# Reordering the fused shared-FFN and attention step on the PE, Vector and Pool queues, and moving the attention padding memsets to Pool

A Trainium2 kernel in raw Bass, reviewed for correctness before it was run.

## The reference

~~~python
import numpy as np
import jax
import jax.numpy as jnp
def _softmax(x, axis=-1):
    return jax.nn.softmax(x, axis=axis)
def _gelu(x):
    return jax.nn.gelu(x, approximate=True)
def _silu(x):
    return jax.nn.silu(x)
def _sigmoid(x):
    return jax.nn.sigmoid(x)
def _layernorm(x, axis=-1, eps=1e-05):
    m = jnp.mean(x, axis=axis, keepdims=True)
    v = jnp.var(x, axis=axis, keepdims=True)
    return (x - m) / jnp.sqrt(v + eps)
def _scatter_add(tgt, idx, src, axis=0):
    return tgt.at[idx].add(src)
def _segment_sum(src, seg, n):
    return jax.ops.segment_sum(src, seg, n)
kernel_name = 'mk_macaron_d1_jaxref_r4_16e6c2'
def setup_inputs(seed: int=0):
    np.random.seed(seed)
    _w = jnp.asarray
    def _L0_attn_setup():
        import jax, jax.numpy as jnp
        import numpy as np
        B, T, C = (4, 1024, 256)
        H = 16
        LS = 64
        EPS = 1e-06
        def rmsnorm(x, w):
            xf = x.astype(jnp.float32)
            y = xf * jax.lax.rsqrt(jnp.mean(xf * xf, axis=-1, keepdims=True) + EPS)
            return y.astype(x.dtype) * w
        key = jax.random.key(seed)
        k1, k2, k3 = jax.random.split(key, 3)
        x = jax.random.normal(k1, (B, T, C), dtype=jnp.float32)
        w_qkv = jax.random.normal(k2, (C, 3 * C), dtype=jnp.float32) * (1.0 / np.sqrt(C))
        ln_w = jnp.ones((C,), dtype=jnp.float32)
        w_proj = jax.random.normal(k3, (C, C), dtype=jnp.float32) * (1.0 / np.sqrt(C))
        return {'x': x, 'w_qkv': w_qkv, 'ln_w': ln_w, 'w_proj': w_proj}
    _L0_attn_in = _L0_attn_setup()
    def _L0_ffn_setup():
        import jax, jax.numpy as jnp
        import numpy as np
        B, S, H = (4, 512, 256)
        E, K = (8, 2)
        I_R, I_S = (4 * H, 8 * H)
        CAP_FACTOR = 1.25
        SCALE = 1.0
        key = jax.random.key(seed)
        ks = jax.random.split(key, 9)
        std = 0.02
        return {'x': jax.random.normal(ks[0], (B, S, H), jnp.float32), 'router_w': std * jax.random.normal(ks[1], (E, H), jnp.float32), 'rg': std * jax.random.normal(ks[2], (E, H, I_R), jnp.float32), 'ru': std * jax.random.normal(ks[3], (E, H, I_R), jnp.float32), 'rd': std * jax.random.normal(ks[4], (E, I_R, H), jnp.float32), 'sg': std * jax.random.normal(ks[5], (H, I_S), jnp.float32), 'su': std * jax.random.normal(ks[6], (H, I_S), jnp.float32), 'sd': std * jax.random.normal(ks[7], (I_S, H), jnp.float32)}
    _L0_ffn_in = _L0_ffn_setup()
    _d = {'L0_attn_x': _L0_attn_in['x'], 'L0_attn_w_qkv': _L0_attn_in['w_qkv'], 'L0_attn_ln_w': _L0_attn_in['ln_w'], 'L0_attn_w_proj': _L0_attn_in['w_proj'], 'L0_ffn_router_w': _L0_ffn_in['router_w'], 'L0_ffn_rg': _L0_ffn_in['rg'], 'L0_ffn_ru': _L0_ffn_in['ru'], 'L0_ffn_rd': _L0_ffn_in['rd'], 'L0_ffn_sg': _L0_ffn_in['sg'], 'L0_ffn_su': _L0_ffn_in['su'], 'L0_ffn_sd': _L0_ffn_in['sd']}
    _x0 = _d['L0_attn_x']
    _d['L0_attn_x'] = jax.random.normal(jax.random.fold_in(jax.random.key(seed), 1), (2, 2048, 256), dtype=_x0.dtype)
    del _x0
    return _d
def reference(L0_attn_x, L0_attn_w_qkv, L0_attn_ln_w, L0_attn_w_proj, L0_ffn_router_w, L0_ffn_rg, L0_ffn_ru, L0_ffn_rd, L0_ffn_sg, L0_ffn_su, L0_ffn_sd):
    def _L0_attn_ref(x, w_qkv, ln_w, w_proj):
        import jax, jax.numpy as jnp
        import numpy as np
        B, T, C = (4, 1024, 256)
        H = 16
        LS = 64
        EPS = 1e-06
        def rmsnorm(x, w):
            xf = x.astype(jnp.float32)
            y = xf * jax.lax.rsqrt(jnp.mean(xf * xf, axis=-1, keepdims=True) + EPS)
            return y.astype(x.dtype) * w
        Bx, Tx, Cx = x.shape
        ng = Tx // LS
        hd = Cx // H
        xg = x.reshape(Bx, ng, LS, Cx)
        qkv = jnp.einsum('bglc,cd->bgld', xg, w_qkv)
        q, k, v = jnp.split(qkv, 3, axis=-1)
        q = rmsnorm(q, ln_w)
        k = rmsnorm(k, ln_w)
        q = q.reshape(Bx, ng, LS, H, hd).transpose(0, 1, 3, 2, 4)
        k = k.reshape(Bx, ng, LS, H, hd).transpose(0, 1, 3, 2, 4)
        v = v.reshape(Bx, ng, LS, H, hd).transpose(0, 1, 3, 2, 4)
        scale = 1.0 / np.sqrt(hd)
        att = jnp.einsum('bghqd,bghkd->bghqk', q, k) * scale
        causal = jnp.tril(jnp.ones((LS, LS), dtype=bool))
        att = jnp.where(causal, att, -jnp.finfo(att.dtype).max)
        att = jax.nn.softmax(att, axis=-1)
        y = jnp.einsum('bghqk,bghkd->bghqd', att, v)
        y = y.transpose(0, 1, 3, 2, 4).reshape(Bx, Tx, Cx)
        return jnp.einsum('btc,cd->btd', y, w_proj)
    def _L0_ffn_ref(x, router_w, rg, ru, rd, sg, su, sd):
        import jax, jax.numpy as jnp
        import numpy as np
        B, S, H = (4, 512, 256)
        E, K = (8, 2)
        I_R, I_S = (4 * H, 8 * H)
        CAP_FACTOR = 1.25
        SCALE = 1.0
        b, s, h = x.shape
        T = b * s
        capacity = max(int(CAP_FACTOR * T / E), 1)
        xf = x.reshape(T, h)
        eps = jnp.finfo(x.dtype).eps
        xn = xf * jax.lax.rsqrt(jnp.mean(xf * xf, axis=-1, keepdims=True) + eps)
        logits = xn @ router_w.T
        probs = jax.nn.softmax(logits, axis=-1)
        topk_p, topk_i = jax.lax.top_k(probs, K)
        rw = topk_p / jnp.sum(topk_p, axis=-1, keepdims=True)
        one_hot = jax.nn.one_hot(topk_i, E, dtype=x.dtype)
        mask = one_hot.sum(1)
        wdense = (one_hot * rw[..., None]).sum(1)
        sel = mask.T.astype(bool)
        order = jnp.argsort(~sel, axis=1, stable=True)
        dispatch = order[:, :capacity]
        count = sel.sum(axis=1)
        valid = (jnp.arange(capacity)[None, :] < count[:, None]).astype(x.dtype)
        xg = xf[dispatch]
        gate = jax.nn.silu(jnp.einsum('ech,ehi->eci', xg, rg))
        up = jnp.einsum('ech,ehi->eci', xg, ru)
        eout = jnp.einsum('eci,eih->ech', gate * up, rd)
        w = jnp.take_along_axis(wdense.T, dispatch, axis=1)
        contrib = eout * (w * valid)[..., None]
        routed = jnp.zeros_like(xf).at[dispatch.reshape(-1)].add(contrib.reshape(-1, h))
        shared = jax.nn.silu(x @ sg) * (x @ su) @ sd
        return shared + SCALE * routed.reshape(b, s, h)
    x = L0_attn_x
    x = x + 0.5 * _L0_ffn_ref(_layernorm(x, axis=-1), L0_ffn_router_w, L0_ffn_rg, L0_ffn_ru, L0_ffn_rd, L0_ffn_sg, L0_ffn_su, L0_ffn_sd)
    x = x + _L0_attn_ref(_layernorm(x, axis=-1), L0_attn_w_qkv, L0_attn_ln_w, L0_attn_w_proj)
    x = x + 0.5 * _L0_ffn_ref(_layernorm(x, axis=-1), L0_ffn_router_w, L0_ffn_rg, L0_ffn_ru, L0_ffn_rd, L0_ffn_sg, L0_ffn_su, L0_ffn_sd)
    return x
_drawn_inputs = setup_inputs
def setup_inputs(seed=0):
    import zlib
    import numpy as np
    out = dict(_drawn_inputs(seed))
    spreads = {'L0_attn_ln_w': (1.0, 0.2)}
    factors = {'L0_ffn_router_w': 3.758, 'L0_ffn_rg': 3.293, 'L0_ffn_ru': 3.254, 'L0_ffn_rd': 3.248}
    for name, (base, spread) in spreads.items():
        noise = np.random.default_rng([zlib.crc32(name.encode()), seed]).standard_normal(out[name].shape)
        drawn = base * np.exp(spread * noise) if base else spread * noise
        out[name] = jnp.asarray(drawn.astype(out[name].dtype))
    for name, factor in factors.items():
        out[name] = (out[name] * factor).astype(out[name].dtype)
    return out
~~~

## The kernel before

This version passed the check below.

Parts that the change does not touch are left out, as marked.

~~~python
import math
from contextlib import ExitStack
import concourse.bass as bass
from concourse import mybir
F32 = mybir.dt.float32
F32R = mybir.dt.float32r
I32 = mybir.dt.int32
ALU = mybir.AluOpType
ACT = mybir.ActivationFunctionType
AX = mybir.AxisListType.X
P = 128
LN_EPS = 1e-5
RMS_EPS = 1e-6
ROUTER_EPS = 2.0 ** -23
FAR = 1.0e6
GROUP = 64
HD = 16
def wait(eng, semaphore, value):
    if value > 0:
        eng.wait_ge(semaphore, value)
def program(nc, x_in, w_qkv, ln_w, w_proj, router_w, rg, ru, rd, sg, su, sd, out):
    B, S, C = x_in.shape
    T = B * S
    E = router_w.shape[0]
    I = rg.shape[2]
    SU = sg.shape[1] // I
    TOPK = 2
    CAP = int(1.25 * T / E)
    KC = C // P
    NCH = I // P
    NT = T // P
    BT = 512 // P
    NB = T // 512
    SB = 512
    EBLOCK = (3 * P, CAP - 3 * P)
    ETILES = (EBLOCK[0] // P, EBLOCK[1] // P)
    MAXT = max(ETILES)
    NEB = 2 * E
    NH = C // HD
    assert C == 256 and KC == 2 and I == 1024 and SU == 2 and NCH == 8 and EBLOCK == (384, 256) and NB == 8
    PIECE = 2 * KC * P + C
    HALF_PIECE = PIECE // 2
    ROW = C + 1 + E
    UNITS = SU + E
    FB = SU * NB + NEB
    VDEEP = 3
    QKROWS = 64 + 3 * HD
    MAXSLOT = E * CAP - 1
    x_rows = x_in.rearrange("b s c -> (b s) c").rearrange("(t p) c -> p t c", p=P)
    out_rows = out.rearrange("b s c -> (b s) c").rearrange("(t p) c -> p t c", p=P)
    with ExitStack() as ctx:
        def dram(name, shape, dt):
            return nc.dram_tensor(name, shape, dt, kind="Internal").ap()
        def sb(name, shape, dt, on=ctx):
            return on.enter_context(nc.sbuf_tensor(name, shape, dt))
        def psum(name, shape):
            return ctx.enter_context(nc.psum_tensor(name, shape, F32))
        def sem(name):
            return ctx.enter_context(nc.semaphore(name))
# ... lines 60 to 177 left out
        W = [w0, w1]
        first_in = [sm["first_in0"], sm["first_in1"], sm["first_in2"]]
        FIRST_COUNT = [48, 48, 80]
# ... lines 181 to 190 left out
        PH = {"s0": 0, "e": NB, "s1": NB + NEB}
        LEN = {"s0": NB, "e": NEB, "s1": NB}
# ... lines 193 to 196 left out
        BEHIND = 2
# ... lines 198 to 201 left out
        STEPS_OF = [{k: block_steps(k) for k in range(NB)} for f in range(2)]
# ... lines 203 to 210 left out
        XR_AT = {(NB - 1, 6): 0, (NB - 1, 7): 1}
        ROW_AT = {4: 0, 6: 1}
        PIECE_AT = [{(b, 6): b for b in range(NB)},
# ... lines 214 to 234 left out
        POOL_CONSTS = 12
# ... lines 236 to 247 left out
        HALF = 8
        XB = NEB // 2
        SADD = (16 * ETILES[0], 16 * ETILES[1])
        FSTEPS = (NB + BEHIND) * NCH // 2
        LAG = {"stats": 4, "z": 5, "keys": 6, "probs": 7, "out": 8}
# ... lines 253 to 258 left out
        FUSED = (chunk(0, "s1", 0, 0), chunk(1, "s0", BEHIND, 0))
# ... lines 260 to 277 left out
        def _(pe):
            def split_product(dst, pairs, n):
# ... lines 280 to 284 left out
                return last
            def gate(n, z, c, buf, ncol):
                w = W[buf]
                wait(pe, sm["silu_done"], bank_before(n) + 1)
                split_product(gate_p[bank_of(n)][:, 0:ncol],
                              [(w[:, 0, c, k * P:(k + 1) * P], w[:, 1, c, k * P:(k + 1) * P],
                                zh[:, z, k, 0:ncol], zl[:, z, k, 0:ncol]) for k in range(KC)], KC).then_inc(sm["gate_full"], 1)
            def up(n, z, c, buf, ncol):
                w = W[buf]
                wait(pe, sm["h_done"], bank_before(n) + 1)
# ... lines 295 to 298 left out
            def out_free(f, phase, b):
# ... lines 300 to 305 left out
                else:
                    prev = before(phase, b)
                    wait(pe, sm["shared_added"], shared_count(f, *prev) if prev else 2 * NB * f)
            def down(n, c, buf, out, tiles):
                wait_hl(pe, n)
                w = W[buf][:, :, c, 2 * KC * P:PIECE]
# ... lines 312 to 319 left out
                last.then_inc(sm["down_done"], 1)
            def down_of(f, phase, b, c):
                buf = buf_of(f, unit_of(phase, b))
                if phase == "e":
# ... lines 324 to 367 left out
            def loaded(f, phase, b, c):
                if b == 0 or (phase == "e" and b % 2 == 0):
                    pe.wait_ge(sm["wl_done"], piece_of(f, unit_of(phase, b), c) + 1)
            def chunk_before(f, phase, b, c):
                if c:
                    return f, phase, b, c - 1
# ... lines 374 to 405 left out
            def z_transpose(t):
# ... lines 407 to 411 left out
                last.then_inc(sm["a_t"], 1)
            def y_transpose(t):
                pe.wait_ge(sm["a_yn"], t + 1)
                for k in range(KC):
                    last = pe.transpose(quad[:, 1, k * P:(k + 1) * P], y_s[:, k * P:(k + 1) * P], ident[:, :])
                last.then_inc(sm["a_yt"], 1)
            def project(t):
                pe.wait_ge(sm["a_yl"], t + 1)
                split_product(quad[:, 1, C:2 * C], [(yh[:, k, :], yl[:, k, :], aw[:, 0, k, 3 * C:4 * C], aw[:, 1, k, 3 * C:4 * C])
                                                    for k in range(KC)], KC).then_inc(sm["a_x"], 1)
            def qkv(t, out):
                pe.wait_ge(sm["a_zl"], t + 1)
                wait(pe, sm["a_vl"], t)
                for dst, c0, c1, done in ((quad[:, 0, :], 0, 2 * C, "a_qk"), (quad[:, 1, 0:C], 2 * C, 3 * C, "a_v")):
                    if c0 and out is not None:
                        pe.wait_ge(sm["a_o"], out + 1)
                    split_product(dst, [(azh[:, k, :], azl[:, k, :], aw[:, 0, k, c0:c1], aw[:, 1, k, c0:c1])
                                        for k in range(KC)], KC).then_inc(sm[done], 1)
            def pair_transposes(src, rows, done):
# ... lines 431 to 433 left out
                last.then_inc(sm[done], 1)
            def scores(t, z, out):
                pe.wait_ge(sm["a_qe"], t + 1)
                pe.wait_ge(sm["a_ke0"], t + 1)
                pe.wait_ge(sm["a_ke1"], t + 1)
                if z is not None:
                    pe.wait_ge(sm["a_qn"], z + 1)
                    pe.wait_ge(sm["a_vl"], z + 1)
                if out is not None:
                    pe.wait_ge(sm["a_o"], out + 1)
                for j in range(NH // 2):
                    o = (j % 4) * P
                    for g, rows in ((1, P), (0, GROUP + 2)):
                        own = slice(GROUP * g, GROUP * g + GROUP)
                        last = pe.matmul(quad[0:rows, j // 4, o:o + P].rearrange("p (r c) -> p r c", r=2), q_t[:, j, g, 0:rows],
                                         k_t[:, j, :, own], start=(g == 1), stop=True, skip_group_check=(g == 0))
                last.then_inc(sm["a_s"], 1)
            def values(t, keys, out):
                pe.wait_ge(sm["a_pl"], t + 1)
# ... lines 453 to 455 left out
                if out is not None:
                    pe.wait_ge(sm["a_o"], out + 1)
                q = t % VDEEP
                for j in range(NH // 2):
# ... lines 460 to 463 left out
            def fused_step(s):
                f, phase, b, c = fused_chunk(s)
                z, keys, probs, out = (tile_at(s, stage) for stage in ("z", "keys", "probs", "out"))
                buf = buf_of(f, unit_of(phase, b))
                n = chunk(f, phase, b, c)
                pf, pb = prep_block(f, phase, b)
                uses = [u for (uf, *key), u in use.items() if uf == 1 and key[0] in "TRM" and key[1] != "e"
                        and (STEPS_OF[1][key[-1]]["M" if key[0] == "M" else key[0]] < (pb, c))]
                if uses:
                    pe.wait_ge(sm["misc_free"], max(uses) + 1)
                if c == 0:
                    ready(f, phase, b)
                if keys is not None:
                    pe.wait_ge(sm["a_qlo"], keys + 1)
                    wait(pe, sm["a_pl"], keys - 1)
                    pair_transposes(qcat, QKROWS, "a_qt")
                if z is not None:
                    if out is not None:
                        pe.wait_ge(sm["a_ysum"], out + 1)
                    z_transpose(z)
                if out is not None:
                    y_transpose(out)
                loaded(f, phase, b, c)
                gate(n, b % 2, c, buf, SB)
                if out is not None:
                    project(out)
                if keys is not None:
                    pe.wait_ge(sm["a_qe"], keys + 1)
                    pair_transposes(kcat, QKROWS, "a_kt")
                if z is not None:
                    qkv(z, out)
                down_of(*chunk_before(f, phase, b, c))
                if probs is not None:
                    pe.wait_ge(sm["a_exp"], probs + 1)
                    wait(pe, sm["a_pl"], probs)
                    if keys is not None:
                        pe.wait_ge(sm["a_ke0"], keys + 1)
                        pe.wait_ge(sm["a_ke1"], keys + 1)
                    pair_transposes(p_s, P, "a_pt")
                up(n, b % 2, c, buf, SB)
                if keys is not None:
                    scores(keys, z, out)
                loaded(f, phase, b, c + 1)
                gate(n + 1, b % 2, c + 1, buf, SB)
                if any(block_at(pf, step, pb, c) is not None for step in ("T", "R", "M")):
                    wait(pe, sm["a_pl"], probs + 1 if probs is not None else upto(s, -LAG["probs"]))
                    prep(pf, pb, c)
                up(n + 1, b % 2, c + 1, buf, SB)
                if probs is not None:
                    values(probs, keys, out)
                if c == 0:
                    out_free(f, phase, b)
                down_of(f, phase, b, c)
                prep(pf, pb, c + 1)
            def fused():
                for s in range(FSTEPS):
                    if s == LAG["z"]:
                        pe.wait_ge(sm["aw_l"], 1)
                        pe.wait_ge(sm["eo_done"], NEB)
                    fused_step(s)
                pe.wait_ge(sm["a_o"], NT)
            pe.wait_ge(sm["pool_const"], POOL_CONSTS)
            prep_transposes(0, 0)
# ... lines 527 to 536 left out
        def _(act):
# ... lines 538 to 550 left out
            def piece_high(f, u, j):
# ... lines 552 to 557 left out
                else:
                    act.wait_ge(sm["a_o"], NT)
                nc.scalar.copy(W[buf_of(f, u)][:, 0, j, :], stage[:, j % 2, :]).then_inc(sm["wh_done"], 1)
            def half_high(f, b, c):
# ... lines 562 to 603 left out
            def queries(t, g):
                own = slice(GROUP * g, GROUP * g + GROUP)
                act.wait_ge(sm["a_qt"], t + 1)
                wait(act, sm["a_s"], t)
                last = nc.scalar.copy(q_t[0:QKROWS, :, g, own], pairs[0:QKROWS, :, own])
                if g:
# ... lines 610 to 619 left out
            def twin(t):
                act.wait_ge(sm["a_qn"], t + 1)
                wait(act, sm["a_kt"], t)
                for dst, q, apart in ((qcat, 0, HD), (kcat, 1, 2 * HD)):
                    twice = dst[:, :, 0:2 * apart].rearrange("p h (n d) -> p h n d", d=apart)[:, :, :, 0:HD]
                    last = nc.scalar.copy(high(twice), heads(qk[:, q, :]).unsqueeze(2).broadcast_to([P, NH, 2, HD]))
                last.then_inc(sm["a_qc"], 1)
            def fused_step(s):
# ... lines 628 to 634 left out
                if out is not None:
                    act.wait_ge(sm["a_yt"], out + 1)
                    wait(act, sm["a_x"], out)
                    nc.scalar.copy(yh[:, :, :], chunks(quad[:, 1, 0:C])).then_inc(sm["a_yh"], 1)
                if z is not None:
                    act.wait_ge(sm["a_t"], z + 1)
                    wait(act, sm["a_v"], z)
                    nc.scalar.copy(azh[:, :, :], chunks(quad[:, 0, 0:C])).then_inc(sm["a_zh"], 1)
                if keys is not None:
                    queries(keys, 1)
                silu(n, SB)
                if keys is not None:
                    act.wait_ge(sm["a_kt"], keys + 1)
                    wait(act, sm["a_s"], keys)
                    nc.scalar.copy(k_t[0:64, :, 0, :], pairs[0:64]).then_inc(sm["a_ke0"], 1)
                if z is not None:
                    act.wait_ge(sm["a_qk"], z + 1)
                    wait(act, sm["a_qke"], z)
                    wait(act, sm["a_qlo"], z)
                    for j in range(2):
                        nc.scalar.activation(qk[:, j, :], quad[:, 0, j * C:(j + 1) * C], ACT.Square,
                                             accum_out=ssq[:, j:j + 1]).then_inc(sm["a_sq"], 1)
                    values_high(z)
                if probs is not None:
                    act.wait_ge(sm["a_pt"], probs + 1)
                    wait(act, sm["a_y"], probs)
                    nc.scalar.copy(ph[:, :, :], pairs).then_inc(sm["a_ph"], 1)
                h_high(n, SB)
                if z is not None:
# ... lines 664 to 669 left out
                if keys is not None:
                    act.wait_ge(sm["a_sub0"], keys + 1)
                    act.wait_ge(sm["a_sub1"], keys + 1)
                    nc.scalar.activation(p_s[:, :, :], p_s[:, :, :], ACT.Exp, scale=float(HD) ** -0.5).then_inc(sm["a_exp"], 1)
                prep(pf, pb, c + 1)
                if 0 <= refill < NCH:
                    piece_high(1, 0, refill + 1)
            def fused():
                for s in range(FSTEPS):
# ... lines 679 to 681 left out
                    if s == LAG["z"]:
                        act.wait_ge(sm["a_pad"], 9)
                        act.wait_ge(sm["a_const"], 1)
                    fused_step(s)
# ... lines 686 to 698 left out
        def _(dve):
# ... lines 700 to 722 left out
            def ln_var1(f, b):
# ... lines 724 to 726 left out
                v.tensor_scalar(var[:, :], lnv2[:, :], 1.0 / C, None, ALU.mult)
                v.tensor_scalar(both[:, 0, :], lnv2[:, :], 1.0 / C, LN_EPS, ALU.mult, ALU.add).then_inc(sm["ln_v"], 1)
                dve.wait_ge(sm["ln_v"], n)
                v.reciprocal(rec[:, :], both[:, 0, :]).then_inc(sm["ln_r"], 1)
                dve.wait_ge(sm["ln_r"], n)
                v.tensor_tensor(msq[:, :], var[:, :], rec[:, :], ALU.mult).then_inc(sm["ln_m"], 1)
                dve.wait_ge(sm["ln_m"], n)
                v.tensor_scalar(both[:, 1, :], msq[:, :], ROUTER_EPS, None, ALU.add).then_inc(sm["ln_var"], 1)
            def ln_rows(f, b):
                dve.wait_ge(sm["ln_rstd"], NB * f + b + 1)
# ... lines 737 to 757 left out
            def logits(f, b):
                dve.wait_ge(sm["misc_full"], use[(f, "R", "s0", b)] + 1)
                both = misc[:, 0, 0:2 * BT * E].rearrange("p (t a e) -> p t e a", a=2, e=E)
                v.tensor_reduce(lg[:, :, :], both, AX, ALU.add).then_inc(sm["misc_free"], 1)
            def add_shared(f, phase, b):
                dve.wait_ge(sm["down_done"], NCH * (blk(f, phase, b) + 1))
# ... lines 764 to 766 left out
                v.scalar_tensor_tensor(out=xs, in0=out_p.rearrange("p a b -> p (a b)"), scalar=0.5, in1=xs,
                                       op0=ALU.mult, op1=ALU.add).then_inc(sm["shared_added"], 1)
            def expert_row(f, b, j):
                par, q = b % 2, b % 4
# ... lines 771 to 803 left out
            TT, TS = v.tensor_tensor, v.tensor_scalar
# ... lines 805 to 820 left out
            def route2(f, k):
# ... lines 822 to 824 left out
                else:
                    v.memset(mask[:, :, 0].bitcast(F32), 0.0)
                TT(lexp[:, par, :], dl[:, :], rstd[:, par, 1, :], ALU.mult).then_inc(sm["rt_gap"], 1)
                then(TT(mask[:, :, 1:BT + 1].rearrange("p e t -> p t e"), oh[:, par, 0, :, :], oh[:, par, 1, :, :], ALU.add))
                v.tensor_tensor_scan(cum[:, :, :].rearrange("p e t -> p (e t)"), seg[:, :, :].rearrange("p e t -> p (e t)"),
                                     mask[:, :, :].rearrange("p e t -> p (e t)").bitcast(F32), 0.0, ALU.mult, ALU.add).then_inc(sm["rt_mask"], 1)
                dve.wait_ge(sm["rt_mask"], NB * f + k + 1)
            def route3(f, k):
                dve.wait_ge(sm["misc_full"], use[(f, "M", k)] + 1)
                at = misc[:, 0, 0:BT * E].rearrange("p (e t) -> p t e", t=BT)
                then(TS(over[:, :, :], at, float(CAP), FAR, ALU.is_ge, ALU.mult))
                TT(pos[:, :, :], over[:, :, :], at, ALU.add).then_inc(sm["misc_free"], 1)
            def route_slots(f, k):
                dve.wait_ge(sm["misc_free"], use[(f, "M", k)] + 1)
# ... lines 839 to 844 left out
            def route4(f, k):
# ... lines 846 to 853 left out
                v.tensor_copy(zn[:, par, :, C], tok[:, BT * k:BT * k + BT])
                TT(zn[:, par, :, C + 1:ROW], spick[:, 0, :, :], spick[:, 1, :, :], ALU.add).then_inc(sm["rt_rows"], 1)
            def h_product(n, ncol):
                dve.wait_ge(sm["silu_done"], n + 1)
                dve.wait_ge(sm["up_full"], n + 1)
                if in_fused(n - 2):
                    wait_hl(dve, n - 2)
                v.tensor_tensor(h_s[:, n % 2, 0:ncol], up_p[bank_of(n)][:, 0:ncol], sg_s[:, n % 2, 0:ncol], ALU.mult).then_inc(sm["h_done"], 1)
            def h_low(n, ncol):
                dve.wait_ge(sm["hh_done"], n + 1)
# ... lines 864 to 902 left out
                        elif phase == "e":
                            if b and 1 <= c <= ETILES[1 - b % 2]:
                                expert_row(f, b - 1, c - 1)
                            if c in ROW_AT and b < NEB - 1:
                                row_low(f, b + 1, ROW_AT[c])
                            if c == 5 and b < NEB - 1:
                                meta(f, b + 1)
                        elif b == 0 and 1 <= c <= ETILES[1]:
                            expert_row(f, NEB - 1, c - 1)
            def fused_low(n):
                dve.wait_ge(sm["hh_done"], n + 1)
                v.tensor_tensor(hl[:, n % 2, :], h_s[:, n % 2, :], hh[:, n % 2, :], ALU.subtract).then_inc(sm["hl_fused"], 1)
            def attention_pads():
                dve.wait_ge(sm["aw_l"], 1)
                v.memset(qcat[:, :, 3 * HD:64], 0.0).then_inc(sm["a_pad"], 1)
                v.memset(kcat[:, :, 3 * HD:64], 0.0).then_inc(sm["a_pad"], 1)
                v.memset(q_t[:, :, 0, GROUP:P].bitcast(F32), 0.0).then_inc(sm["a_pad"], 1)
                v.memset(q_t[:, :, 1, 0:GROUP].bitcast(F32), 0.0).then_inc(sm["a_pad"], 1)
                v.memset(k_t[0:64, :, 1, :].bitcast(F32), 0.0).then_inc(sm["a_pad"], 1)
                v.memset(k_t[64:128, :, 0, :].bitcast(F32), 0.0).then_inc(sm["a_pad"], 1)
                v.memset(k_t[96:128, :, 1, :].bitcast(F32), 0.0).then_inc(sm["a_pad"], 1)
                v.memset(q_t[96:128, :, 0, 0:GROUP].bitcast(F32), 0.0).then_inc(sm["a_pad"], 1)
                v.memset(q_t[96:128, :, 1, GROUP:P].bitcast(F32), 0.0).then_inc(sm["a_pad"], 1)
            chunks = lambda ap: ap.rearrange("p (k c) -> p k c", k=KC)
            pairs = misc[:, :, :].rearrange("p b (j c) -> p (b j) c", c=P)
            def stats(t):
                m = t % 2
                dve.wait_ge(sm["shared_added"], shared_count(0, "s1", t // BT))
                v.bn_stats(ast[:, :], xtile(t)).then_inc(sm["av"], 1)
                dve.wait_ge(sm["av"], 3 * t + 1)
                v.bn_aggr(amv[:, m, :], ast[:, :]).then_inc(sm["av"], 1)
                dve.wait_ge(sm["av"], 3 * t + 2)
                v.tensor_scalar(ave[:, m:m + 1], amv[:, m, 1:2], LN_EPS, None, ALU.add).then_inc(sm["av"], 1)
            def normal(t):
                m = t % 2
                dve.wait_ge(sm["a_rs"], t + 1)
                wait(dve, sm["a_t"], t)
                v.tensor_scalar(azn[:, :], xtile(t), amv[:, m, 0:1], ard[:, m:m + 1], ALU.subtract, ALU.mult).then_inc(sm["a_zn"], 1)
            def values_low(t):
                dve.wait_ge(sm["a_vh"], t + 1)
                q = t % VDEEP
# ... lines 944 to 949 left out
                last.then_inc(sm["a_vl"], 1)
            def qk_normal(t):
                dve.wait_ge(sm["a_qr"], t + 1)
                wait(dve, sm["a_qlo"], t)
                for j in range(2):
# ... lines 955 to 957 left out
            def masked(t):
                dve.wait_ge(sm["a_s"], t + 1)
                wait(dve, sm["a_pt"], t)
                v.tensor_tensor(p_s[:, :, :], quad[:, :, :].rearrange("p b (h c) -> p (b h) c", c=GROUP),
                                causal[:, :].unsqueeze(1).broadcast_to([P, NH, GROUP]), ALU.add).then_inc(sm["a_masked"], 1)
            def highest(t):
                dve.wait_ge(sm["a_masked"], t + 1)
                wait(dve, sm["a_sub0"], t)
                v.tensor_reduce(smax[:, :], p_s[:, :, :], AX, ALU.max).then_inc(sm["a_max"], 1)
            def subtracted(t):
                dve.wait_ge(sm["a_max"], t + 1)
                v.tensor_tensor(p_s[:, HALF:NH, :], p_s[:, HALF:NH, :],
                                smax[:, HALF:NH].unsqueeze(2).broadcast_to([P, NH - HALF, GROUP]), ALU.subtract).then_inc(sm["a_sub1"], 1)
            def outputs(t):
                dve.wait_ge(sm["a_y"], t + 1)
# ... lines 973 to 982 left out
                y_heads = y_s[:, :].rearrange("p (h d) -> p h d", d=HD)
                v.tensor_tensor(y_heads, y_heads, rden[:, :].unsqueeze(2).broadcast_to([P, NH, HD]), ALU.mult).then_inc(sm["a_yn"], 1)
            def row_sums(t):
                dve.wait_ge(sm["a_exp"], t + 1)
                wait(dve, sm["a_yn"], t)
                v.tensor_reduce(den_a[:, :], p_s[:, :, :], AX, ALU.add).then_inc(sm["a_den"], 1)
            def banks(s):
                f, phase, b, c = fused_chunk(s)
                prep_banks(*prep_block(f, phase, b), c)
            def others(s, second):
                if s >= 0:
                    f, phase, b, c = fused_chunk(s)
                    prep_others(*prep_block(f, phase, b), c + second)
            def fused_step(s):
                f, phase, b, c = fused_chunk(s)
                z, keys, probs, out, ahead = (tile_at(s, stage) for stage in ("z", "keys", "probs", "out", "stats"))
                n = chunk(f, phase, b, c)
                if out is not None:
                    dve.wait_ge(sm["a_yh"], out + 1)
                    v.tensor_tensor(yl[:, :, :], chunks(quad[:, 1, 0:C]), yh[:, :, :], ALU.subtract).then_inc(sm["a_yl"], 1)
                if ahead is not None and c:
                    stats(ahead)
                if z is not None:
                    dve.wait_ge(sm["a_zh"], z + 1)
                    v.tensor_tensor(azl[:, :, :], chunks(quad[:, 0, 0:C]), azh[:, :, :], ALU.subtract).then_inc(sm["a_zl"], 1)
                if s == 0:
                    half_low(0, NEB - 1, NCH - 1)
                others(s - 1, 0)
                if ahead is not None and c:
                    normal(ahead)
                if out is not None:
                    dve.wait_ge(sm["a_x"], out + 1)
                    v.tensor_tensor(xtile(out), quad[:, 1, C:2 * C], xtile(out), ALU.add).then_inc(sm["a_o"], 1)
                if probs is not None:
                    row_sums(probs)
                if keys is not None:
                    dve.wait_ge(sm["a_kt"], keys + 1)
                    wait(dve, sm["a_s"], keys)
                    v.tensor_copy(k_t[64:128, :, 1, :], pairs[64:128]).then_inc(sm["a_ke1"], 1)
                if z is not None:
                    dve.wait_ge(sm["a_sq"], 2 * z + 2)
                    wait(dve, sm["a_qr"], z)
                    v.tensor_scalar(qke[:, :], ssq[:, :], 1.0 / C, RMS_EPS, ALU.mult, ALU.add).then_inc(sm["a_qke"], 1)
                    values_low(z)
                    qk_normal(z)
                others(s - 1, 1)
                prev = before(phase, b) if phase == "s1" or b else ("s1", NB - 1)
                if s == 0:
                    for j in range(ETILES[1]):
                        expert_row(0, NEB - 1, j)
                elif c == 0:
                    add_shared(0 if prev[0] == "s1" else 1, *prev)
                h_product(n, SB)
                if probs is not None:
                    dve.wait_ge(sm["a_ph"], probs + 1)
                    v.tensor_tensor(pl[:, :, :], pairs, ph[:, :, :], ALU.subtract).then_inc(sm["a_pl"], 1)
                if keys is not None:
                    masked(keys)
                fused_low(n)
                if keys is not None:
                    highest(keys)
                if ahead is not None and c == 0:
                    stats(ahead)
                h_product(n + 1, SB)
                if keys is not None:
                    subtracted(keys)
                banks(s)
                if probs is not None:
                    outputs(probs)
                if ahead is not None and c == 0:
                    normal(ahead)
                fused_low(n + 1)
            def fused():
                for s in range(FSTEPS):
                    if s == 2:
                        dve.wait_ge(sm["aw_h"], 1)
                        v.tensor_tensor(aw[:, 1, :, :], aw_s[:, :, :], aw[:, 0, :, :], ALU.subtract).then_inc(sm["aw_l"], 1)
                    if s == 3:
                        attention_pads()
                    if s == LAG["z"]:
                        dve.wait_ge(sm["a_const"], 1)
                    fused_step(s)
                others(FSTEPS - 1, 0)
                others(FSTEPS - 1, 1)
            v.memset(ones[:, :].bitcast(F32), 1.0)
            v.memset(mhalf[:, :], -0.5)
            v.memset(seg[:, :, :], 1.0)
            v.memset(euler[:, :], math.e).then_inc(sm["rt"], 1)
            dve.wait_ge(sm["rt"], 1)
            v.memset(seg[:, :, 0], 0.0)
            ln_stats(0, 0)
# ... lines 1074 to 1096 left out
        def _(pool):
            g = nc.gpsimd
            k = [0]
            def then(ins):
                k[0] += 1
                ins.then_inc(sm["pool_const"], 1)
                pool.wait_ge(sm["pool_const"], k[0])
            g.memset(ident[:, :], 0.0)
            g.memset(below_s[:, :], 1.0)
# ... lines 1106 to 1112 left out
                own = causal[row:row + GROUP, :]
                then(g.affine_select(out=own, in_=own, compare_op=ALU.is_ge, fill=-3.0e38, base=0,
                                     pattern=[[-1, GROUP]], channel_multiplier=1))
            then(g.iota(itok[:, 3 * NT:3 * NT + 1], pattern=[[0, 1]], base=T, channel_multiplier=1))
            then(g.tensor_copy(empty[:, C:C + 1], itok[:, 3 * NT:3 * NT + 1]))
            tile_expert = lambda o: itok[:, o:o + BT * E].rearrange("p (t e) -> p t e", e=E)
            for dst, src, args in ((tok[:, :], itok[:, 0:NT], dict(pattern=[[P, NT]], base=0, channel_multiplier=1)),
                                   (prio[:, :, :], tile_expert(NT), dict(pattern=[[0, BT], [-1, E]], base=E, channel_multiplier=0)),
                                   (base[:, :, :], tile_expert(2 * NT), dict(pattern=[[0, BT], [CAP, E]], base=0, channel_multiplier=0))):
                then(g.iota(src, **args))
                then(g.tensor_copy(dst, src))
            assert k[0] == POOL_CONSTS, k[0]
            def attention_consts():
                for par in range(2):
                    pool.wait_ge(sadd[par], SADD[par] * XB)
                g.memset(vv[:, :, :, :, :].bitcast(F32), 0.0).then_inc(sm["a_const"], 1)
                pool.wait_ge(sm["a_const"], 1)
            def root(t):
                m = t % 2
                pool.wait_ge(sm["av"], 3 * t + 3)
                g.tensor_tensor(ard[:, m:m + 1], ave[:, m:m + 1], mhalf[:, 0:1], ALU.pow).then_inc(sm["a_rs"], 1)
            def piece_low(j):
                pool.wait_ge(sm["wh_done"], piece_of(1, 0, j) + 1)
                w = W[buf_of(1, 0)]
                g.tensor_tensor(w[:, 1, j, :], stage[:, j % 2, :], w[:, 0, j, :], ALU.subtract).then_inc(sm["wl_done"], 1)
            def fused_step(s):
                f, phase, b, c = fused_chunk(s)
                z, keys, ahead = (tile_at(s, stage) for stage in ("z", "keys", "stats"))
                n = chunk(f, phase, b, c)
                if ahead is not None and c:
                    root(ahead)
                if z is not None:
                    pool.wait_ge(sm["a_qke"], z + 1)
                    g.tensor_tensor(qkr[:, :], qke[:, :], mhalf[:, 0:2], ALU.pow).then_inc(sm["a_qr"], 1)
                prep_fused(s)
                if z is not None:
                    pool.wait_ge(sm["a_qc"], z + 1)
                    heads = lambda ap: ap.rearrange("p (h d) -> p h d", d=HD)
                    g.tensor_tensor(qcat[:, :, 2 * HD:3 * HD].bitcast(F32R), heads(qk[:, 0, :]), qcat[:, :, 0:HD], ALU.subtract)
                    g.tensor_tensor(kcat[:, :, HD:2 * HD].bitcast(F32R), heads(qk[:, 1, :]), kcat[:, :, 0:HD],
                                    ALU.subtract).then_inc(sm["a_qlo"], 1)
                if keys is not None:
                    pool.wait_ge(sm["a_max"], keys + 1)
                    g.tensor_tensor(p_s[:, 0:HALF, :], p_s[:, 0:HALF, :],
                                    smax[:, 0:HALF].unsqueeze(2).broadcast_to([P, HALF, GROUP]), ALU.subtract).then_inc(sm["a_sub0"], 1)
                if ahead is not None and c == 0:
                    root(ahead)
                refill = c - 2 if phase == "s1" and b == NB - 1 else c + NCH - 2 if phase == "s0" and b == 0 else -1
                if 0 <= refill < NCH:
                    piece_low(refill)
                    piece_low(refill + 1)
            def ln(f, k):
                pool.wait_ge(sm["ln_var"], NB * f + k + 1)
                g.tensor_tensor(rstd[:, k % 2, :, :].rearrange("p a t -> p (a t)"), vare[:, k % 2, :, :].rearrange("p a t -> p (a t)"),
                                mhalf[:, 0:2 * BT], ALU.pow).then_inc(sm["ln_rstd"], 1)
            def weight_exp(f, k):
                pool.wait_ge(sm["rt_gap"], NB * f + k + 1)
                g.tensor_tensor(wexp[:, k % 2, :], euler[:, :], lexp[:, k % 2, :], ALU.pow).then_inc(sm["rt_exp"], 1)
            def scatter(f, k, tiles=range(BT)):
                pool.wait_ge(sm["rt_slot"], NB * f + k + 1)
                pool.wait_ge(sm["rt_rows"], NB * f + k + 1)
                if k == 0:
                    pool.wait_ge(sm["init"], 16 * NB * (f + 1))
                for j in tiles:
                    t = BT * k + j
# ... lines 1178 to 1193 left out
            def expert_sums(f):
                for b in range(NEB):
                    par, q = b % 2, b % 4
                    wait(pool, sadd[1 - par], SADD[1 - par] * (XB * f + (b + 1) // 2))
                    pool.wait_ge(sm["eo_done"], NEB * f + b + 1)
                    for j in range(ETILES[par]):
                        g.indirect_dma_start(out=y_d[f], out_offset=bass.IndirectOffsetOnAxis(ap=tmeta[:, q, j:j + 1], axis=0),
                                             in_=eo[:, par, j, :], in_offset=None, bounds_check=T - 1,
                                             oob_is_err=False, compute_op=ALU.add).then_inc(sadd[par], 16)
            def sums(f):
                for par in range(2):
                    pool.wait_ge(y_sv[par], 16 * NB // 2 * (f + 1))
                expert_sums(f)
            ln(0, 0)
            weight_exp(0, 0)
            ln(0, 1)
            scatter(0, 0)
            for k in range(1, NB):
                if k + 1 < NB:
                    ln(0, k + 1)
                weight_exp(0, k)
                scatter(0, k)
            sums(0)
            for s in range(FSTEPS):
                if s == 2:
                    attention_consts()
                fused_step(s)
            for k in range(BEHIND, NB):
                if k + 1 < NB:
                    ln(1, k + 1)
                weight_exp(1, k)
                scatter(1, k)
            sums(1)
        @block.sync
        def _(sp):
            def load_piece(f, u, j):
                p = piece_of(f, u, j)
                sp.wait_ge(sm["wl_done"], p - 1)
# ... lines 1232 to 1240 left out
                sp.dma_start(st_[:, 0:KC * P].rearrange("p (k i) -> p k i", k=KC), gate).then_inc(st_in[j % 2], 16)
                sp.dma_start(st_[:, KC * P:2 * KC * P].rearrange("p (k i) -> p k i", k=KC), up).then_inc(st_in[j % 2], 16)
                sp.dma_start(st_[:, 2 * KC * P:PIECE], down).then_inc(st_in[j % 2], 16)
            def save_z(f, b):
# ... lines 1245 to 1273 left out
            INIT_TILES = E * CAP // P // NB
# ... lines 1275 to 1361 left out
_INS = ["L0_attn_x", "L0_attn_w_qkv", "L0_attn_ln_w", "L0_attn_w_proj", "L0_ffn_router_w", "L0_ffn_rg", "L0_ffn_ru",
        "L0_ffn_rd", "L0_ffn_sg", "L0_ffn_su", "L0_ffn_sd"]
_OUT = ((2, 2048, 256), "float32")
def kernel(**inputs):
# ... lines 1366 to 1370 left out
    for name in _INS:
        a = np.ascontiguousarray(inputs[name])
        arrays[f"in_{name}"] = a
        args.append(nc.dram_tensor(f"in_{name}", a.shape, mybir.dt.from_np(a.dtype), kind="ExternalInput").ap())
    shape, dtype = _OUT
    args.append(nc.dram_tensor("out_dram", shape, mybir.dt.from_np(np.dtype(dtype)), kind="ExternalOutput").ap())
# ... lines 1377 to 1380 left out
~~~

## The change

The change shortens the critical path of the fused loop, where the shared-expert FFN and the attention tiles share one software pipeline. On block-boundary steps the previous block's last down-projection and `add_shared` move earlier. That lets the next tile's layer-norm statistics start sooner, and `scores` moves behind the second gate product to give its inputs time. On the last steps, which have no new tile to transpose, the FFN products go ahead of the attention work. The zero padding of `qcat`, `kcat`, `q_t` and `k_t` goes from the Vector queue to the less loaded Pool queue.

~~~diff
--- before.py
+++ after.py
@@ -472,40 +472,51 @@
                 if uses:
                     pe.wait_ge(sm["misc_free"], max(uses) + 1)
                 if c == 0:
                     ready(f, phase, b)
+                last_tiles, early_down = z is None, z is None or c == 0
                 if keys is not None:
                     pe.wait_ge(sm["a_qlo"], keys + 1)
                     wait(pe, sm["a_pl"], keys - 1)
                     pair_transposes(qcat, QKROWS, "a_qt")
                 if z is not None:
                     if out is not None:
                         pe.wait_ge(sm["a_ysum"], out + 1)
                     z_transpose(z)
-                if out is not None:
+                if out is not None and not last_tiles:
                     y_transpose(out)
                 loaded(f, phase, b, c)
                 gate(n, b % 2, c, buf, SB)
+                if out is not None and last_tiles:
+                    y_transpose(out)
+                if early_down:
+                    down_of(*chunk_before(f, phase, b, c))
                 if out is not None:
                     project(out)
                 if keys is not None:
                     pe.wait_ge(sm["a_qe"], keys + 1)
                     pair_transposes(kcat, QKROWS, "a_kt")
                 if z is not None:
                     qkv(z, out)
-                down_of(*chunk_before(f, phase, b, c))
+                if early_down:
+                    up(n, b % 2, c, buf, SB)
+                else:
+                    down_of(*chunk_before(f, phase, b, c))
                 if probs is not None:
                     pe.wait_ge(sm["a_exp"], probs + 1)
                     wait(pe, sm["a_pl"], probs)
                     if keys is not None:
                         pe.wait_ge(sm["a_ke0"], keys + 1)
                         pe.wait_ge(sm["a_ke1"], keys + 1)
                     pair_transposes(p_s, P, "a_pt")
-                up(n, b % 2, c, buf, SB)
-                if keys is not None:
+                if not early_down:
+                    up(n, b % 2, c, buf, SB)
+                if keys is not None and c:
                     scores(keys, z, out)
                 loaded(f, phase, b, c + 1)
                 gate(n + 1, b % 2, c + 1, buf, SB)
+                if keys is not None and c == 0:
+                    scores(keys, z, out)
                 if any(block_at(pf, step, pb, c) is not None for step in ("T", "R", "M")):
                     wait(pe, sm["a_pl"], probs + 1 if probs is not None else upto(s, -LAG["probs"]))
                     prep(pf, pb, c)
                 up(n + 1, b % 2, c + 1, buf, SB)
@@ -911,19 +922,8 @@
                             expert_row(f, NEB - 1, c - 1)
             def fused_low(n):
                 dve.wait_ge(sm["hh_done"], n + 1)
                 v.tensor_tensor(hl[:, n % 2, :], h_s[:, n % 2, :], hh[:, n % 2, :], ALU.subtract).then_inc(sm["hl_fused"], 1)
-            def attention_pads():
-                dve.wait_ge(sm["aw_l"], 1)
-                v.memset(qcat[:, :, 3 * HD:64], 0.0).then_inc(sm["a_pad"], 1)
-                v.memset(kcat[:, :, 3 * HD:64], 0.0).then_inc(sm["a_pad"], 1)
-                v.memset(q_t[:, :, 0, GROUP:P].bitcast(F32), 0.0).then_inc(sm["a_pad"], 1)
-                v.memset(q_t[:, :, 1, 0:GROUP].bitcast(F32), 0.0).then_inc(sm["a_pad"], 1)
-                v.memset(k_t[0:64, :, 1, :].bitcast(F32), 0.0).then_inc(sm["a_pad"], 1)
-                v.memset(k_t[64:128, :, 0, :].bitcast(F32), 0.0).then_inc(sm["a_pad"], 1)
-                v.memset(k_t[96:128, :, 1, :].bitcast(F32), 0.0).then_inc(sm["a_pad"], 1)
-                v.memset(q_t[96:128, :, 0, 0:GROUP].bitcast(F32), 0.0).then_inc(sm["a_pad"], 1)
-                v.memset(q_t[96:128, :, 1, GROUP:P].bitcast(F32), 0.0).then_inc(sm["a_pad"], 1)
             chunks = lambda ap: ap.rearrange("p (k c) -> p k c", k=KC)
             pairs = misc[:, :, :].rearrange("p b (j c) -> p (b j) c", c=P)
             def stats(t):
                 m = t % 2
@@ -1007,32 +1007,41 @@
                     v.tensor_tensor(azl[:, :, :], chunks(quad[:, 0, 0:C]), azh[:, :, :], ALU.subtract).then_inc(sm["a_zl"], 1)
                 if s == 0:
                     half_low(0, NEB - 1, NCH - 1)
                 others(s - 1, 0)
-                if ahead is not None and c:
-                    normal(ahead)
-                if out is not None:
-                    dve.wait_ge(sm["a_x"], out + 1)
-                    v.tensor_tensor(xtile(out), quad[:, 1, C:2 * C], xtile(out), ALU.add).then_inc(sm["a_o"], 1)
-                if probs is not None:
+                if probs is not None and c == 0:
                     row_sums(probs)
-                if keys is not None:
-                    dve.wait_ge(sm["a_kt"], keys + 1)
-                    wait(dve, sm["a_s"], keys)
-                    v.tensor_copy(k_t[64:128, :, 1, :], pairs[64:128]).then_inc(sm["a_ke1"], 1)
-                if z is not None:
-                    dve.wait_ge(sm["a_sq"], 2 * z + 2)
-                    wait(dve, sm["a_qr"], z)
-                    v.tensor_scalar(qke[:, :], ssq[:, :], 1.0 / C, RMS_EPS, ALU.mult, ALU.add).then_inc(sm["a_qke"], 1)
-                    values_low(z)
-                    qk_normal(z)
-                others(s - 1, 1)
                 prev = before(phase, b) if phase == "s1" or b else ("s1", NB - 1)
                 if s == 0:
                     for j in range(ETILES[1]):
                         expert_row(0, NEB - 1, j)
                 elif c == 0:
                     add_shared(0 if prev[0] == "s1" else 1, *prev)
+                if ahead is not None and c:
+                    normal(ahead)
+                if out is not None:
+                    dve.wait_ge(sm["a_x"], out + 1)
+                    v.tensor_tensor(xtile(out), quad[:, 1, C:2 * C], xtile(out), ALU.add).then_inc(sm["a_o"], 1)
+                if probs is not None and c:
+                    row_sums(probs)
+                if ahead is not None and c == 0:
+                    stats(ahead)
+                if keys is not None:
+                    dve.wait_ge(sm["a_kt"], keys + 1)
+                    wait(dve, sm["a_s"], keys)
+                    v.tensor_copy(k_t[64:128, :, 1, :], pairs[64:128]).then_inc(sm["a_ke1"], 1)
+                if ahead is not None and c == 0:
+                    normal(ahead)
+                if z is not None:
+                    dve.wait_ge(sm["a_sq"], 2 * z + 2)
+                    wait(dve, sm["a_qr"], z)
+                    v.tensor_scalar(qke[:, :], ssq[:, :], 1.0 / C, RMS_EPS, ALU.mult, ALU.add).then_inc(sm["a_qke"], 1)
+                    if c:
+                        values_low(z)
+                    qk_normal(z)
+                    if c == 0:
+                        values_low(z)
+                others(s - 1, 1)
                 h_product(n, SB)
                 if probs is not None:
                     dve.wait_ge(sm["a_ph"], probs + 1)
                     v.tensor_tensor(pl[:, :, :], pairs, ph[:, :, :], ALU.subtract).then_inc(sm["a_pl"], 1)
@@ -1040,26 +1049,20 @@
                     masked(keys)
                 fused_low(n)
                 if keys is not None:
                     highest(keys)
-                if ahead is not None and c == 0:
-                    stats(ahead)
                 h_product(n + 1, SB)
                 if keys is not None:
                     subtracted(keys)
                 banks(s)
                 if probs is not None:
                     outputs(probs)
-                if ahead is not None and c == 0:
-                    normal(ahead)
                 fused_low(n + 1)
             def fused():
                 for s in range(FSTEPS):
                     if s == 2:
                         dve.wait_ge(sm["aw_h"], 1)
                         v.tensor_tensor(aw[:, 1, :, :], aw_s[:, :, :], aw[:, 0, :, :], ALU.subtract).then_inc(sm["aw_l"], 1)
-                    if s == 3:
-                        attention_pads()
                     if s == LAG["z"]:
                         dve.wait_ge(sm["a_const"], 1)
                     fused_step(s)
                 others(FSTEPS - 1, 0)
@@ -1121,8 +1124,25 @@
                                    (base[:, :, :], tile_expert(2 * NT), dict(pattern=[[0, BT], [CAP, E]], base=0, channel_multiplier=0))):
                 then(g.iota(src, **args))
                 then(g.tensor_copy(dst, src))
             assert k[0] == POOL_CONSTS, k[0]
+            def attention_pads():
+                pool.wait_ge(sm["aw_l"], 1)
+                g.memset(qcat[:, :, 3 * HD:64], 0.0).then_inc(sm["a_pad"], 1)
+                g.memset(kcat[:, :, 3 * HD:64], 0.0).then_inc(sm["a_pad"], 1)
+                g.memset(q_t[:, :, 0, GROUP:P].bitcast(F32), 0.0).then_inc(sm["a_pad"], 1)
+                g.memset(q_t[:, :, 1, 0:GROUP].bitcast(F32), 0.0).then_inc(sm["a_pad"], 1)
+                pool.wait_ge(sm["a_pad"], 4)
+                g.memset(k_t[0:64, :, 1, :].bitcast(F32), 0.0).then_inc(sm["a_pad"], 1)
+                pool.wait_ge(sm["a_pad"], 5)
+                g.memset(k_t[64:128, :, 0, :].bitcast(F32), 0.0).then_inc(sm["a_pad"], 1)
+                pool.wait_ge(sm["a_pad"], 6)
+                g.memset(k_t[96:128, :, 1, :].bitcast(F32), 0.0).then_inc(sm["a_pad"], 1)
+                pool.wait_ge(sm["a_pad"], 7)
+                g.memset(q_t[96:128, :, 0, 0:GROUP].bitcast(F32), 0.0).then_inc(sm["a_pad"], 1)
+                pool.wait_ge(sm["a_pad"], 8)
+                g.memset(q_t[96:128, :, 1, GROUP:P].bitcast(F32), 0.0).then_inc(sm["a_pad"], 1)
+                pool.wait_ge(sm["a_pad"], 9)
             def attention_consts():
                 for par in range(2):
                     pool.wait_ge(sadd[par], SADD[par] * XB)
                 g.memset(vv[:, :, :, :, :].bitcast(F32), 0.0).then_inc(sm["a_const"], 1)
@@ -1138,9 +1158,9 @@
             def fused_step(s):
                 f, phase, b, c = fused_chunk(s)
                 z, keys, ahead = (tile_at(s, stage) for stage in ("z", "keys", "stats"))
                 n = chunk(f, phase, b, c)
-                if ahead is not None and c:
+                if ahead is not None:
                     root(ahead)
                 if z is not None:
                     pool.wait_ge(sm["a_qke"], z + 1)
                     g.tensor_tensor(qkr[:, :], qke[:, :], mhalf[:, 0:2], ALU.pow).then_inc(sm["a_qr"], 1)
@@ -1154,10 +1174,8 @@
                 if keys is not None:
                     pool.wait_ge(sm["a_max"], keys + 1)
                     g.tensor_tensor(p_s[:, 0:HALF, :], p_s[:, 0:HALF, :],
                                     smax[:, 0:HALF].unsqueeze(2).broadcast_to([P, HALF, GROUP]), ALU.subtract).then_inc(sm["a_sub0"], 1)
-                if ahead is not None and c == 0:
-                    root(ahead)
                 refill = c - 2 if phase == "s1" and b == NB - 1 else c + NCH - 2 if phase == "s0" and b == 0 else -1
                 if 0 <= refill < NCH:
                     piece_low(refill)
                     piece_low(refill + 1)
@@ -1215,8 +1233,9 @@
                 scatter(0, k)
             sums(0)
             for s in range(FSTEPS):
                 if s == 2:
+                    attention_pads()
                     attention_consts()
                 fused_step(s)
             for k in range(BEHIND, NB):
                 if k + 1 < NB:
~~~

## The check

The check is the build for the chip, then a run in the instruction-level simulator with its race detector on. The run must end, and the outputs must be finite and agree with the reference within bounds. The ways it can end:

A. it passes
B. a data race: two accesses to the same memory (SBUF, PSUM or DRAM) that nothing orders, a PSUM bank conflict among them
C. a semaphore race: a wait that different increments can meet, or an increment or clear that is not ordered with a wait and can change what the wait sees
D. deadlock or hang: instructions wait on each other for ever, whether the build finds the cycle, the simulator stops, or the run times out
E. NaN or inf turns up in an output or on the way
F. wrong values: finite, but they differ from the reference by more than the check allows
G. a read of memory that was never written or still holds another tile's data, or an access out of bounds
H. the build refuses the kernel: no space, an operand or instruction that the hardware rules do not allow, or a check of the builder such as low-precision accumulation
I. the chip stops the program with an error

## The review, before the run

There are 40 steps (`FSTEPS`). With `LAG`, stats run at s=4..35, z at 5..36, keys at 6..37, probs at 7..38 and out at 8..39. Steps with c == 0 are s=0, 4, ..., 36.

**Cycle risk at c == 0.** The Vector engine now runs `add_shared` before the `a_x` wait and the `a_o` increment.
- `add_shared` needs `down_done` for chunk 7 of the previous block. The v half of `qkv` waits on `a_o`, so a down product left after `qkv` would deadlock.
- `early_down` is true for every c == 0, so PE runs `gate(n)`, down, `project`, the `kcat` transposes, `qkv`, `up(n)`.
- That down needs only `hl` of n-1, made by the last Vector operation of the previous step. No cycle.

**Pool root moved to the front.** `root` waits for `av` = 3t+3.
- `stats(ahead)` now precedes the Vector engine's `a_qke`, and `normal` comes after `root` can run.
- Everything ahead of `stats` needs Pool only through what it issued before this step (for instance `a_sub0` feeding `a_exp`).
- `others(s - 1, 0)` cannot need this step's `prep_fused`. Pool already waited for `a_qke` first, and that increment came after `others(s - 1, 0)`.
- At s=4, `root(0)` waits for `stats(0)`, which follows `add_shared(0, "s1", 0)`. Sound.

**Later `scores` at c == 0.** It now follows `gate(n + 1)`, which needs `silu(n)` and so only `gate(n)`. `masked(keys)` follows `h_product(n)`, whose `up(n)` comes earlier. `prep` still follows `scores`, and `up(n + 1)` needs `h_done` of n. Acyclic.

**Last steps, s=37..39.** `y_transpose` moves after `gate(n)`, which waits only on the previous step's silu. ACT's `a_yt` wait comes before `silu(n)`, and PE reaches that transpose without needing `silu(n)`.

**Buffers and banks.**
- `hl`/`hh`: down(n-1) still precedes `up(n)`, so `h_product(n)`'s `up_full` wait still protects both slots.
- `out_p`: `out_free` stays after `add_shared`'s reader and before the new block's first down.
- `quad`: order within each bank is unchanged. At c == 0 `qk_normal` may read bank 0 while ACT's `values_high` reads bank 1. The Trainium skill's PSUM page makes the collision unit bank × quadrant, so these do not meet. `scores` waits for both `a_qn` and `a_vl`, so swapping those two is covered.
- `misc`: the chain `a_qe`, `a_ke0`/`a_ke1`, `a_pl` is unchanged.
- `azn`: `normal(ahead)` waits `a_t` ≥ z+1, which this step's `z_transpose` supplies earlier.
- `den_a`, `p_s`: earlier `row_sums` still waits `a_exp` and `a_yn`, and precedes `masked`.
- x: `add_shared` now precedes `others(s - 1, 1)`, but the block being prepared is not the block being updated.

**Padding on Pool.** Nine memsets give nine `a_pad` increments, from one engine.
- ACT waits for 9. The Vector copy into `k_t[64:128, :, 1, :]` overlaps the pad of `k_t[96:128, :, 1, :]`, which is now cross-engine. It is ordered because Pool waits `a_pad` 9 before `attention_consts` increments `a_const`, and the Vector engine waits `a_const` at s=5.
- PE reads the padded `qcat`/`kcat` only after `a_qlo`, a later Pool increment. It reads `q_t`/`k_t` after `a_qe` and `a_ke1`.
- The GPSIMD page says consecutive Pool instructions do not order the cores. The pads are pairwise disjoint and the final wait closes them.
- Pool blocks on `aw_l`, which the Vector engine raises at its own s=2 without needing Pool's s=2.
- The memset through `bitcast(F32)` has a Pool precedent in `vv`. Starts at partitions 64 and 96 keep the earlier ranges.

**Least trusted place:** the pads run one step earlier and on another engine, while the allocation of these buffers is not shown. If they overlay expert-phase memory, `aw_l` must cover its last use. It follows the Vector engine's steps 0 and 1, including the last `expert_row`, and the `aw_h` wait. That should suffice.

Numerics are unchanged: no sum on any tile is reordered.

Chances: A 0.84, B 0.05, C 0.02, D 0.05, E 0.005, F 0.015, G 0.005, H 0.01, I 0.005.

Forecast: A

## The result

The version passed the check. It also gave the right result on a Trainium2 chip.

## An earlier try

An earlier version of this change failed with a data race:

~~~text
RaceCondition: Serialization hazard (Pool instruction with Q7 core 4 writing SBUF partitions 64-79 then Pool instruction with Q7 core 0 writing SBUF partitions 64-79): the earlier instruction is Pool instruction #145 and engine Pool is only synchronized with Pool instructions through #93 when the current instruction issues; two Q7 cores both reading, or both writing, the same 16 SBUF partitions at the same time can corrupt data and hang the Pool engine (seen on trn2 hardware). Make the Pool engine wait for the earlier instruction's completion before it issues the current one.
Earlier instruction:
I-29820 :  PL Memset out=[dt.float32@q_t_set+128:[[2048, 128], [256, 8], [1, 64]]] mode=Const constant=0  update:S[a_pad]++1
Current instruction:
I-29822 :  PL Memset out=[dt.float32@k_t_set+131072:[[2048, 64], [256, 8], [1, 128]]] mode=Const constant=0  update:S[a_pad]++1
~~~

From that version to this one:

~~~diff
--- before.py
+++ after.py
@@ -1125,23 +1125,29 @@
                 then(g.iota(src, **args))
                 then(g.tensor_copy(dst, src))
             assert k[0] == POOL_CONSTS, k[0]
             def attention_pads():
                 pool.wait_ge(sm["aw_l"], 1)
                 g.memset(qcat[:, :, 3 * HD:64], 0.0).then_inc(sm["a_pad"], 1)
                 g.memset(kcat[:, :, 3 * HD:64], 0.0).then_inc(sm["a_pad"], 1)
                 g.memset(q_t[:, :, 0, GROUP:P].bitcast(F32), 0.0).then_inc(sm["a_pad"], 1)
                 g.memset(q_t[:, :, 1, 0:GROUP].bitcast(F32), 0.0).then_inc(sm["a_pad"], 1)
+                pool.wait_ge(sm["a_pad"], 4)
                 g.memset(k_t[0:64, :, 1, :].bitcast(F32), 0.0).then_inc(sm["a_pad"], 1)
+                pool.wait_ge(sm["a_pad"], 5)
                 g.memset(k_t[64:128, :, 0, :].bitcast(F32), 0.0).then_inc(sm["a_pad"], 1)
+                pool.wait_ge(sm["a_pad"], 6)
                 g.memset(k_t[96:128, :, 1, :].bitcast(F32), 0.0).then_inc(sm["a_pad"], 1)
+                pool.wait_ge(sm["a_pad"], 7)
                 g.memset(q_t[96:128, :, 0, 0:GROUP].bitcast(F32), 0.0).then_inc(sm["a_pad"], 1)
+                pool.wait_ge(sm["a_pad"], 8)
                 g.memset(q_t[96:128, :, 1, GROUP:P].bitcast(F32), 0.0).then_inc(sm["a_pad"], 1)
+                pool.wait_ge(sm["a_pad"], 9)
             def attention_consts():
                 for par in range(2):
                     pool.wait_ge(sadd[par], SADD[par] * XB)
                 g.memset(vv[:, :, :, :, :].bitcast(F32), 0.0).then_inc(sm["a_const"], 1)
                 pool.wait_ge(sm["a_const"], 1)
             def root(t):
                 m = t % 2
                 pool.wait_ge(sm["av"], 3 * t + 3)
                 g.tensor_tensor(ard[:, m:m + 1], ave[:, m:m + 1], mhalf[:, 0:1], ALU.pow).then_inc(sm["a_rs"], 1)
~~~

## Which parts matter

Each of these was run through the same check:

- the change without its part at lines 508 to 1028 (from `if any(block_at(pf, step, pb, c) is not None for step in ("T", "R", "M`) of the kernel before: failed with a data race ("RaceCondition: Single-core race (core 0) / WRITE(vv) without proper synchronization with prior op WRITE(vv) which is DVE instruction #1088, but this WRITE is only synchronized with DVE instructions through #1087. / Prior Instruction I-24620 : DVE TensorTensor wait:S[a_vh]>=1 out=[dt.float32r@vv_set+64:[[3072, 64], [128, 8], [1, 16]]] in=[dt.float32@quad_set+512:[[1024, 64], [32, 8], [1, 16]], dt.float32r@vv_set:[[3072, 64], [128, 8], [1, 16]]] op=AluOpType.subtract ")
- the change without its part at lines 1035 to 1045 (from `h_product(n, SB)`) of the kernel before: deadlocked ("DeadlockException: Deadlock detected! / simulate(): machine quiescent with 54 timeline(s) still parked — deadlock: /   core 0 I-18886: parked on SemWait { wait: SyncWait { sync_type: semaphore, id: 170, ant_name: Some("a_t"), wait_mode: sem_ge_imm, wait_value: Some(1), wait_reg: None }, receive_overhead_ns: 8 }")

## Why

**Padding memsets on Pool.** This is the one place where a shown run isolates the rule.
- In the earlier try the nine memsets had no waits between them. The tool stopped at a write to `k_t_set+131072` issued with no wait for an earlier write to `q_t_set+128`.
- The row step is 2048, so offset 131072 is partition 64. The pair is therefore `q_t[:, :, 1, 0:GROUP]` and `k_t[64:128, :, 0, :]`. They share no byte.
- The message places core 4 on partitions 64-79 for the first memset and core 0 on the same partitions for the second. The cores are evidently counted from an instruction's first partition, so a new start moves the work to other cores.
- The waits on `a_pad` now separate the memsets. By the same reading, the changes of start to 64 (wait 4 or wait 5, either of which covers the fourth memset), to 96 (wait 6) and back to the first partition for the `vv` memset (wait 9) are the ones that matter. Waits 4, 7 and 8 each stand between memsets with the same start partition. No run removes them one by one.

**Pads against the data written later.** The Vector copy into `k_t[64:128, :, 1, :]` covers the pad of `k_t[96:128, :, 1, :]`.
- The pads were earlier in the same Vector queue; now they are on another engine.
- Pool executes `pool.wait_ge(sm["a_pad"], 9)`, and only then does the `vv` memset raise `a_const`. Vector waits for `a_const` at `s == LAG["z"]`.
- Calling `attention_consts()` before `attention_pads()` would break that chain (not run), but a second chain orders the same copy: it waits for `a_kt`, which PE raises after its wait for `a_qlo`, and Pool raises `a_qlo` after its own wait for `a_pad` of 9.

**`add_shared` moved forward.** At c == 0 Vector runs `add_shared`, then the wait on `a_x` and the increment of `a_o`. PE runs `gate(n)`, the early `down_of`, `project`, then `qkv`, whose v half waits for `a_o`.
- With the down product left after `qkv`, PE would stand before it waiting for `a_o`. Vector would stand in `add_shared` waiting for `down_done`.
- That cycle would first appear at s=8, where out=0 and c=0 (not run). `early_down` prevents it.

**Root first on Pool.** Pool now runs `root(ahead)`, then the power that raises `a_qr`. Vector runs `stats(ahead)`, then `qk_normal(z)`, which waits for `a_qr`.
- Had `stats` stayed late at c == 0, Vector would stop in `qk_normal(3)` at s=8, with `stats(4)` after it. Pool would stop in `root(4)`, with the `a_qr` increment after it (not run in that form).

**Runs with a part left out.** Both runs are hybrids, so they show that the parts belong together and do not test a single reordering.
- Without lines 508 to 1028, the old block with `values_low(z)` stays while the new copy before `h_product` is still added. Vector then writes `vv` twice for one tile. This fits the reported race of two writes to `vv`; the tool shows the prior one alone, a Vector write under `a_vh` ≥ 1, which is t=0.
- Without lines 1035 to 1045, the inserted block is missing while the old calls are still removed, so no step calls `normal`. `azn` is never made. In code order `normal(0)` belongs to Vector's s=4, then `z_transpose(0)` on PE and ACT's wait for `a_t` ≥ 1 at s=5. The parked wait for `a_t` of 1 fits that ACT wait. The tool shows one of 54 parked timelines and names no engine, and the wait inside `z_transpose` is in lines left out.

**Not settled.** The later `scores` at c == 0, the order on the last steps, and the swap of `values_low` and `qk_normal` are supported by the pass and the code only. Whether the padded buffers reuse expert-phase memory is in lines left out; the race detector reported nothing there.

## On a chip

This version also gave the right result on a Trainium2 chip. That run does not show that every timing of the Pool cores or of the PSUM banks was met, since such overlaps depend on timing. The tool message says two cores writing the same partitions can corrupt data and hang the engine, as seen on trn2 hardware, so the `a_pad` waits matter there too.

## The review in hindsight

The forecast was right. What decided it was the tracing of the cycles at c == 0: the early down product before `qkv`, and `stats` before `root` and `a_qr`.

There is one real flaw: "The pads are pairwise disjoint and the final wait closes them." The pads are disjoint, but that was the wrong test. In the earlier try they were equally disjoint and the tool still refused `q_t[:, :, 1, 0:GROUP]` followed by `k_t[64:128, :, 0, :]`. A wait after the last memset would not have helped, because the hazard lies between the fourth and the sixth. The code gave a hint of this: the memsets start at partitions 0, 64 and 96, and each one with a new start has its own wait before it. Those inner waits were the safeguard, and the review gave them no role.

A smaller gap: the argument that `others(s - 1, 0)` cannot need this step's `prep_fused` rests on `a_qke`, which does not exist at s=4, where z is None. The review called s=4 sound on other grounds without closing that point.

## What to carry to other kernels

When several memsets or elementwise operations move to the Pool queue, compare their start partitions as well as their bytes. An instruction that starts at another partition can put a different Q7 core on the same 16 partitions, and where both read or both write them the tool refuses that even for disjoint tensors unless a wait or an explicit drain on Pool covers the earlier instruction. When work moves earlier on one engine, list each engine's order at that step and check, for every wait now moved forward, that the increment it needs does not depend on anything that stands after that wait; where it does, move the increment forward too, or keep the wait behind the work that the increment depends on.
